# Look-ahead distances for scores, bias add and exp in the raw-Bass causal attention pipeline, including the hand-over between query tiles

A Trainium2 kernel in raw Bass, reviewed for correctness before it was run.

## The reference

~~~python
import numpy as np
import jax
import jax.numpy as jnp
def _softmax(x, axis=-1):
    return jax.nn.softmax(x, axis=axis)
def _gelu(x):
    return jax.nn.gelu(x, approximate=True)
def _silu(x):
    return jax.nn.silu(x)
def _sigmoid(x):
    return jax.nn.sigmoid(x)
def _layernorm(x, axis=-1, eps=1e-05):
    m = jnp.mean(x, axis=axis, keepdims=True)
    v = jnp.var(x, axis=axis, keepdims=True)
    return (x - m) / jnp.sqrt(v + eps)
def _scatter_add(tgt, idx, src, axis=0):
    return tgt.at[idx].add(src)
def _segment_sum(src, seg, n):
    return jax.ops.segment_sum(src, seg, n)
kernel_name = 'mk_cond_resid_d1_seqx_r2_9c6411'
def setup_inputs(seed: int=0):
    np.random.seed(seed)
    _w = jnp.asarray
    def _rec_inputs():
        import jax
        import jax.numpy as jnp
        _rk = jax.random.key(seed)
        x = -0.0002928 + 1 * jax.random.normal(jax.random.fold_in(_rk, 1), (2, 2048, 512), jnp.float32)
        _lenS = 2048 - jax.random.randint(jax.random.fold_in(_rk, 7), (2,), 0, max(1, 2048 // 4) + 1, jnp.int32)
        _lenS2 = 2048 - jax.random.randint(jax.random.fold_in(_rk, 8), (2,), 0, max(1, 2048 // 4) + 1, jnp.int32)
        fside_16xSxS_0 = -5.72187e-05 + 0.999849 * jax.random.normal(jax.random.fold_in(_rk, 11), (16, 2048, 2048), jnp.float32)
        cond_64 = -0.0265395 + 0.99382 * jax.random.normal(jax.random.fold_in(_rk, 13), (2, 64), jnp.float32)
        _validS = jnp.arange(2048)[None, :] < _lenS[:, None]
        _validS2 = jnp.arange(2048)[None, :] < _lenS2[:, None]
        _causal = jnp.tril(jnp.ones((2048, 2048), dtype=bool))
        mask_BxS_bk0 = jnp.logical_not(jnp.broadcast_to(_validS[:, :], (2, 2048)))
        return (x, fside_16xSxS_0, cond_64, mask_BxS_bk0)
    x, fside_16xSxS_0, cond_64, mask_BxS_bk0 = _rec_inputs()
    def _L0_cond_setup():
        import jax, jax.numpy as jnp
        import numpy as np
        B, N, DIM, H, DH = (2, 1024, 512, 16, 64)
        INNER = H * DH
        EPS = 1e-05
        def layernorm(x, g):
            mean = jnp.mean(x, axis=-1, keepdims=True)
            var = jnp.var(x, axis=-1, keepdims=True)
            return (x - mean) * jax.lax.rsqrt(var + EPS) * g
        key = jax.random.key(seed)
        ks = jax.random.split(key, 10)
        x = jax.random.normal(ks[0], (B, N, DIM), dtype=jnp.float32)
        attn_bias = jax.random.normal(ks[1], (H, N, N), dtype=jnp.float32)
        mask = jax.random.randint(ks[2], (B, N), 0, 2).astype(bool)
        g_in = jnp.ones((DIM,), dtype=jnp.float32)
        null_attn_bias = jax.random.normal(ks[3], (H,), dtype=jnp.float32)
        null_kv = jax.random.normal(ks[4], (2, DH), dtype=jnp.float32)
        Wq = jax.random.normal(ks[5], (DIM, INNER), dtype=jnp.float32) * 0.02
        Wkv = jax.random.normal(ks[6], (DIM, 2 * DH), dtype=jnp.float32) * 0.02
        Wo = jax.random.normal(ks[7], (INNER, DIM), dtype=jnp.float32) * 0.02
        g_out = jnp.ones((DIM,), dtype=jnp.float32)
        return {'x': x, 'attn_bias': attn_bias, 'mask': mask, 'g_in': g_in, 'null_attn_bias': null_attn_bias, 'null_kv': null_kv, 'Wq': Wq, 'Wkv': Wkv, 'Wo': Wo, 'g_out': g_out}
    _L0_cond_all = _L0_cond_setup()
    _L0_cond_in = {k: v for k, v in _L0_cond_all.items() if k in ('g_in', 'null_attn_bias', 'Wq', 'Wkv', 'Wo', 'g_out')}
    del _L0_cond_all
    return {'x': x, 'fside_16xSxS_0': fside_16xSxS_0, 'cond_64': cond_64, 'mask_BxS_bk0': mask_BxS_bk0, 'L0_cond_g_in': _L0_cond_in['g_in'], 'L0_cond_null_attn_bias': _L0_cond_in['null_attn_bias'], 'L0_cond_Wq': _L0_cond_in['Wq'], 'L0_cond_Wkv': _L0_cond_in['Wkv'], 'L0_cond_Wo': _L0_cond_in['Wo'], 'L0_cond_g_out': _L0_cond_in['g_out']}
def reference(x, fside_16xSxS_0, cond_64, mask_BxS_bk0, L0_cond_g_in, L0_cond_null_attn_bias, L0_cond_Wq, L0_cond_Wkv, L0_cond_Wo, L0_cond_g_out):
    import jax
    import jax.numpy as jnp
    def _L0_cond_ref(x, attn_bias, mask, g_in, null_attn_bias, null_kv, Wq, Wkv, Wo, g_out):
        import jax, jax.numpy as jnp
        import numpy as np
        B, N, DIM, H, DH = (2, 1024, 512, 16, 64)
        INNER = H * DH
        EPS = 1e-05
        def layernorm(x, g):
            mean = jnp.mean(x, axis=-1, keepdims=True)
            var = jnp.var(x, axis=-1, keepdims=True)
            return (x - mean) * jax.lax.rsqrt(var + EPS) * g
        b, n, _ = x.shape
        scale = DH ** (-0.5)
        xn = layernorm(x, g_in)
        q = (xn @ Wq).reshape(b, n, H, DH).transpose(0, 2, 1, 3) * scale
        kv = xn @ Wkv
        k, v = (kv[..., :DH], kv[..., DH:])
        nk = jnp.broadcast_to(null_kv[0], (b, 1, DH))
        nv = jnp.broadcast_to(null_kv[1], (b, 1, DH))
        k = jnp.concatenate([nk, k], axis=1)
        v = jnp.concatenate([nv, v], axis=1)
        sim = jnp.einsum('bhid,bjd->bhij', q, k)
        null_col = jnp.broadcast_to(null_attn_bias[:, None, None], (H, n, 1))
        bias = jnp.concatenate([null_col, attn_bias], axis=-1)
        sim = sim + bias
        neg = -jnp.finfo(sim.dtype).max
        j = n + 1
        causal_mask = jnp.triu(jnp.ones((n, j), dtype=bool), k=j - n + 1)
        sim = jnp.where(causal_mask, neg, sim)
        mask_p = jnp.pad(mask, ((0, 0), (1, 0)), constant_values=True)
        sim = jnp.where(mask_p[:, None, None, :], sim, neg)
        attn = jax.nn.softmax(sim, axis=-1)
        out = jnp.einsum('bhij,bjd->bhid', attn, v)
        out = out.transpose(0, 2, 1, 3).reshape(b, n, INNER)
        out = out @ Wo
        return layernorm(out, g_out)
    x = x + _L0_cond_ref(x, fside_16xSxS_0, mask_BxS_bk0, L0_cond_g_in, L0_cond_null_attn_bias, cond_64, L0_cond_Wq, L0_cond_Wkv, L0_cond_Wo, L0_cond_g_out)
    return x
_drawn_inputs = setup_inputs
def setup_inputs(seed=0):
    import zlib
    import numpy as np
    out = dict(_drawn_inputs(seed))
    spreads = {'L0_cond_g_in': (1.0, 0.2), 'L0_cond_g_out': (1.0, 0.2)}
    factors = {}
    for name, (base, spread) in spreads.items():
        noise = np.random.default_rng([zlib.crc32(name.encode()), seed]).standard_normal(out[name].shape)
        drawn = base * np.exp(spread * noise) if base else spread * noise
        out[name] = jnp.asarray(drawn.astype(out[name].dtype))
    for name, factor in factors.items():
        out[name] = (out[name] * factor).astype(out[name].dtype)
    return out
~~~

## The kernel before

This version passed the check below.

Parts that the change does not touch are left out, as marked.

~~~python
from contextlib import ExitStack
import concourse.bass as bass
from concourse import mybir
F32 = mybir.dt.float32
F16 = mybir.dt.float16
ALU = mybir.AluOpType
ACT = mybir.ActivationFunctionType
AX_X = mybir.AxisListType.X
ABSMAX = bass.bass_isa.ReduceOp.absmax
P = 128
DH = 64
GROUP = 4
CHUNK = GROUP * P
EXP = 2 * CHUNK
AHEAD = 3
TP = 4
BODY = 8
EPS = 1e-5
FAR = 1e30
PSCALE = 16384.0
MASK_ONE, MASK_FAR = 32768.0, 60000.0
def cond_attention(nc, x, bias, cond, mask, g_in, null_bias, wq, wkv, wo, g_out, out):
    B, N, D = x.shape
    H = bias.shape[0]
    INNER = H * DH
    QT = N // P
    C = D // P
    CO = INNER // P
    STEPS = H * B
    TURNS = STEPS // BODY
    NSN = DH + H
    assert B == 2 and D == C * P and BODY == 4 * B and STEPS % BODY == 0
    with ExitStack() as ctx:
        def sb(name, shape, dt):
            return ctx.enter_context(nc.sbuf_tensor(name, shape, dt))
        def sem(name):
            return ctx.enter_context(nc.semaphore(name))
        ident = sb("ident", [P, P], F32)
        wqh = sb("wqh", [P, C, INNER], F16)
        wql = sb("wql", [P, C, INNER], F16)
        wkh = sb("wkh", [P, C, 2, DH], F16)
        wkl = sb("wkl", [P, C, 2, DH], F16)
        wvh = sb("wvh", [P, C, NSN], F16)
        wvl = sb("wvl", [P, C, NSN], F16)
        woh = sb("woh", [P, CO, D], F16)
        wol = sb("wol", [P, CO, D], F16)
        gcol = sb("gcol", [P, C], F32)
        gout = sb("gout", [P, D], F32)
        nv = sb("nv", [P, DH], F32)
        nb = sb("nb", [P, H], F32)
        maxes = sb("maxes", [P, 12], F32)
        allmax = sb("allmax", [P, 12], F32)
        sc = sb("sc", [P, 12], F32)
        powers = sb("powers", [P, 4], F32)
        k1 = sb("k1", [P, B, N], F16)
        k2 = sb("k2", [P, B, N], F16)
        v = sb("v", [P, QT, B, 2, DH], F16)
        xin = sb("xin", [P, B, D], F32)
        xres = sb("xres", [P, B, D], F32)
        xth = sb("xth", [P, C, B, P], F16)
        xtl = sb("xtl", [P, C, B, P], F16)
        qa = sb("qa", [P, 2, H, B, P], F16)
        qb = sb("qb", [P, 2, H, B, P], F16)
        st = sb("st", [P, B, 8], F32)
        xst = sb("xst", [P, B, 2], F32)
        yst = sb("yst", [P, B, 2], F32)
        bs = sb("bs", [P, 2 * N], F32)
        ps = sb("ps", [P, 4, N], F32)
        pth = sb("pth", [P, 4, GROUP * P], F16)
        ptl = sb("ptl", [P, 4, GROUP * P], F16)
        rowmin = sb("rowmin", [P, BODY, 4], F32)
        start = sb("start", [P, BODY], F32)
        nsn = sb("nsn", [P, 3, B, H], F32)
        negm = sb("negm", [P, 2, B, H], F32)
# ... lines 75 to 89 left out
        sp = ctx.enter_context(nc.psum_tensor("sp", [P, 2, CHUNK], F32))
        tp = ctx.enter_context(nc.psum_tensor("tp", [P, TP, 512], F32))
        op = ctx.enter_context(nc.psum_tensor("op", [P, 2, 512], F32))
        wq_in, wkv_in, wo_in = sem("wq_in"), sem("wkv_in"), sem("wo_in")
        small_in, mask_in = sem("small_in"), sem("mask_in")
        x_in, xres_in = sem("x_in"), sem("xres_in")
        bias_in = [sem(f"bias_in{k}") for k in range(4)]
        y_out = sem("y_out")
        ident_ready = sem("ident_ready")
        maxes_ready = sem("maxes_ready")
        allmax_ready = sem("allmax_ready")
        square_ready = sem("square_ready")
        root_ready = sem("root_ready")
        xvar_ready = sem("xvar_ready")
        xstd_ready = sem("xstd_ready")
        yvar_ready = sem("yvar_ready")
        ystd_ready = sem("ystd_ready")
        weights_ready = sem("weights_ready")
        dve_passed = sem("dve_passed")
        pool_passed = sem("pool_passed")
        dve_link = sem("dve_link")
        pool_link = sem("pool_link")
        xn_ready = sem("xn_ready")
        qb_ready = sem("qb_ready")
        unit_full = sem("unit_full")
        unit_high = sem("unit_high")
        unit_free = sem("unit_free")
        scores_full = sem("scores_full")
        biased = sem("biased")
        bias_ready = sem("bias_ready")
        start_ready = sem("start_ready")
        exp_done = sem("exp_done")
        pv_done = sem("pv_done")
        o_out = sem("o_out")
        null_shift = sem("null_shift")
        null_p = sem("null_p")
        den_ready = sem("den_ready")
        o_sum = sem("o_sum")
        att_ready = sem("att_ready")
        y_ready = sem("y_ready")
        def stand(eng, passed):
            eng.sem_inc(passed, 1)
        def bc(row, n):
            return row.rearrange("(a n) -> a n", a=1).broadcast_to([P, n])
        def span(i, n):
            return slice(i, i + n) if isinstance(i, int) else bass.ds(i, n)
        def blocks(t):
            return t + 1
        def groups(t):
            return [range(g, min(g + GROUP, t + 1)) for g in range(0, t + 1, GROUP)]
        def chunk(t, ck, width=CHUNK):
            return ck * width, min((ck + 1) * width, (t + 1) * P)
        def exps(t):
            return -(-(t + 1) * P // EXP)
        def bias_slots(t):
            return 4 if 4 * (t + 1) * P <= 2 * N else 2
        def early_edges(t):
            return -(-(AHEAD + 2 * len(groups(t))) // (B * len(groups(t))))
        def bias_row(t, h, a, e):
            at = (h % bias_slots(t)) * (2 * N // bias_slots(t))
            return bs[:, at + a:at + e]
        UX, UQ = B, H // 4
        UP = UX + UQ + 2
        UE = B * (CO // GROUP) + B
        pro_base, epi_base, loop_base, last_base = {0: 0}, {}, {}, {}
        pro_high, epi_high, loop_high, last_high = {0: 0}, {}, {}, {}
        u, hi, group_at, exp_at, bias_at = UP, UP, {}, {}, {}
        ngroup = nexp = 0
        uses = [0] * 4
        for t in range(QT):
            G = len(groups(t))
            loop_base[t], loop_high[t] = u, hi
            n = BODY * G * (TURNS - 1) + AHEAD
            u, hi = u + n, hi + n
            if t + 1 < QT:
                pro_base[t + 1], pro_high[t + 1] = u, hi
                u, hi = u + UP, hi + UP
            if t > 0:
                epi_base[t - 1], epi_high[t - 1] = u, hi
                u, hi = u + UE, hi + UE - B
            last_base[t], last_high[t] = u - n, hi - n
            u, hi = u + STEPS * G - n, hi + STEPS * G - n
            group_at[t], exp_at[t], bias_at[t] = ngroup, nexp, list(uses)
            ngroup += STEPS * G
            nexp += STEPS * exps(t)
            for k in range(bias_slots(t)):
                uses[k] += H // bias_slots(t)
        epi_base[QT - 1], epi_high[QT - 1] = u, hi
        def locate(t, it, f):
            G = len(groups(t))
            it, f = it + f // (BODY * G), f % (BODY * G)
            return it, f, f // G, f % G
        def here(it, f, t):
            return not isinstance(it, int) or locate(t, it, f)[0] < TURNS
        def unit_base(it, f, early, last):
            return early if not isinstance(it, int) or it < TURNS - 1 or f < AHEAD else last
        def unit_of(t, it, f):
            return unit_base(it, f, loop_base[t], last_base[t]) + BODY * len(groups(t)) * it + f
        def high_of(t, it, f):
            return unit_base(it, f, loop_high[t], last_high[t]) + BODY * len(groups(t)) * it + f
        def slot_of(t, it, f):
            return (unit_base(it, f, loop_base[t], last_base[t]) + f) % TP
        def group_of(t, it, f):
            return group_at[t] + BODY * len(groups(t)) * it + f
        def tile_loop(eng, t, first, turn, between):
            first()
            if t == 0:
                turn(0)
            with eng.Fori(int(t == 0), TURNS - 1) as it:
                turn(it)
            between()
            turn(TURNS - 1)
        def look_ahead(t, it, take, take_next):
            G = len(groups(t))
            ahead = AHEAD + 2 * G
            def at(f):
                if here(it, f + ahead, t):
                    take(*locate(t, it, f + ahead)[0:2])
                elif t + 1 < QT:
                    n = f + ahead - BODY * G
                    todo = 2 * len(groups(t + 1))
                    if n < todo:
                        take_next(n)
                    if f == BODY * G - 1:
                        for m in range(n + 1, todo):
                            take_next(m)
            return at
        block = ctx.enter_context(nc.Block())
        @block.sync
        def _(eng):
            eng.dma_start(wkv32, wkv.rearrange("(c p) n -> p c n", p=P)).then_inc(wkv_in, 16)
            eng.dma_start(wq32, wq.rearrange("(c p) n -> p c n", p=P)).then_inc(wq_in, 16)
            eng.dma_start(xin[:, :, :], x[:, 0:P, :].rearrange("b p d -> p b d")).then_inc(x_in, 16)
            eng.dma_start(wo32, wo.rearrange("(c p) n -> p c n", p=P)).then_inc(wo_in, 16)
            def load_bias(t, it, k):
                L, S, G = (t + 1) * P, bias_slots(t), len(groups(t))
                h = 4 * it + k
                if isinstance(it, int) and h < S:
                    if t > 0:
                        last = H - S + h if bias_slots(t - 1) == S else H - 1
                        eng.wait_ge(biased, group_at[t - 1] + len(groups(t - 1)) * B * (last + 1))
                else:
                    eng.wait_ge(biased, group_at[t] + G * B * (h - S + 1))
                eng.dma_start(bias_row(t, k, 0, L), bias[h, t * P:(t + 1) * P, 0:L]).then_inc(bias_in[k % S], 16)
            eng.wait_ge(weights_ready, 1)
            for t in range(QT):
                for k in range(2):
                    load_bias(t, 0, k)
                if t > 1:
                    eng.wait_ge(y_ready, B * (t - 1))
                    eng.dma_start(out[:, (t - 2) * P:(t - 1) * P, :].rearrange("b p d -> p b d"), y[:, :, :]
                                  ).then_inc(y_out, 16)
                if t + 1 < QT:
                    eng.wait_ge(unit_full, pro_base[t] + B)
                    eng.dma_start(xin[:, :, :], x[:, (t + 1) * P:(t + 2) * P, :].rearrange("b p d -> p b d")
                                  ).then_inc(x_in, 16)
                if t > 0:
                    eng.dma_start(xres[:, :, :], x[:, (t - 1) * P:t * P, :].rearrange("b p d -> p b d")
                                  ).then_inc(xres_in, 16)
                for k in range(2, 4):
                    load_bias(t, 0, k)
                with eng.Fori(1, TURNS) as it:
                    for k in range(4):
                        load_bias(t, it, k)
            for t in (QT - 1, QT):
                eng.wait_ge(y_ready, B * t)
                eng.dma_start(out[:, (t - 1) * P:t * P, :].rearrange("b p d -> p b d"), y[:, :, :]
                              ).then_inc(y_out, 16)
                if t < QT:
                    eng.dma_start(xres[:, :, :], x[:, t * P:(t + 1) * P, :].rearrange("b p d -> p b d")
                                  ).then_inc(xres_in, 16)
            eng.wait_ge(y_out, 16 * QT)
        @block.gpsimd
        def _(eng):
# ... lines 264 to 278 left out
            def inverse_std(a, eps):
                link(nc.gpsimd.tensor_scalar(a[:, :, 1], a[:, :, 1], eps, None, ALU.add))
                return nc.gpsimd.tensor_tensor(a[:, :, 1], a[:, :, 1], powers[:, 1:1 + B], ALU.pow)
            def x_std(t):
                eng.wait_ge(xvar_ready, t + 1)
                inverse_std(xst, EPS).then_inc(xstd_ready, 1)
            def edge(t, it, k):
                S = bias_slots(t)
# ... lines 287 to 294 left out
            def keep_maxima(t, it):
                eng.wait_ge(biased, group_of(t, it, BODY * len(groups(t))))
                ck = len(groups(t)) - 1
                return nc.gpsimd.tensor_copy(negm[:, t % 2, :, span(4 * it, 4)],
                                             rowmin[:, :, ck].rearrange("p (h b) -> p b h", b=B))
            def denominators(t):
# ... lines 301 to 304 left out
                link(nc.gpsimd.tensor_tensor(den[:, :, :], pn[:, :, :], rsum[:, r, 0, :, :], ALU.add))
                if exps(t) > 1:
                    link(nc.gpsimd.tensor_tensor(den[:, :, :], den[:, :, :], rsum[:, r, 1, :, :], ALU.add))
                nc.gpsimd.tensor_scalar(den[:, :, :], den[:, :, :], PSCALE, None, ALU.mult).then_inc(den_ready, 1)
                for b in range(B):
# ... lines 310 to 314 left out
                    if b + 1 < B:
                        link(ins)
                    else:
                        ins.then_inc(o_sum, 1)
            def rows_out(t):
# ... lines 320 to 333 left out
            first_bias(0)
            for t in range(QT):
                def first():
                    if t + 1 < QT:
                        x_std(t + 1)
                def turn(it):
                    for k in range(early_edges(t), 4):
                        edge(t, it, k)
                    if not isinstance(it, int) or it < TURNS - 1:
                        keep_maxima(t, it)
                        null_starts(t, it + 1)
                        for k in range(early_edges(t)):
                            edge(t, it + 1, k)
                    else:
                        link(keep_maxima(t, it))
                        if t + 1 < QT:
                            first_bias(t + 1)
                def between():
# ... lines 352 to 354 left out
                tile_loop(eng, t, first, turn, between)
            denominators(QT - 1)
            rows_out(QT - 1)
        @block.tensor
        def _(eng):
# ... lines 360 to 362 left out
            def products(dst, pairs):
                for i, (a, m) in enumerate(pairs):
                    ins = nc.tensor.matmul(dst, a, m, start=i == 0, stop=i == len(pairs) - 1, skip_group_check=True)
                return ins
            def prologue(t):
                u0 = pro_base[t]
# ... lines 369 to 399 left out
            def epilogue(t):
# ... lines 401 to 412 left out
                for b in range(B):
                    unit(un)
                    eng.wait_ge(unit_free, u0 + (b + 1) * (CO // GROUP))
                    products(tp[:, un % TP, 0:D],
                             [(a[:, b, c, :], w[:, c, :])
                              for c in range(CO) for a, w in ((ath, woh), (ath, wol), (atl, woh))]
                             ).then_inc(unit_full, 1)
                    un += 1
            def scores(t, it, f):
                it, f, j, ck = locate(t, it, f)
                h = 4 * it + j // 2
                a, e = chunk(t, ck)
                n = group_of(t, it, f)
                if not isinstance(n, int) or n > 1:
                    eng.wait_ge(biased, n - 1)
                dst = sp[:, f % 2, 0:e - a]
                nc.tensor.matmul(dst, qa[:, t % 2, h, j % 2, :], k1[:, j % 2, a:e], start=True, stop=False,
                                 skip_group_check=True)
                nc.tensor.matmul(dst, qb[0:DH + 1, t % 2, h, j % 2, :], k2[0:DH + 1, j % 2, a:e], start=False,
                                 stop=True, skip_group_check=True).then_inc(scores_full, 1)
            def turn_p(t, it, f):
                it, f, j, g = locate(t, it, f)
                unit(unit_of(t, it, f))
                if g % 2 == 0:
                    eng.wait_ge(exp_done, exp_at[t] + exps(t) * (BODY * it + j) + g // 2 + 1)
                for i, kb in enumerate(groups(t)[g]):
                    ins = nc.tensor.transpose(tp[:, slot_of(t, it, f), i * P:(i + 1) * P],
                                              ps[:, j % 4, kb * P:(kb + 1) * P], ident[:, :])
                ins.then_inc(unit_full, 1)
            def times_v(t, it, f):
                it, f, j, g = locate(t, it, f)
                eng.wait_ge(unit_free, unit_of(t, it, f) + 1)
                if g == 0 and j % 4 == 0:
                    n = t * (STEPS // 4) + 2 * it + j // 4
                    if not isinstance(n, int) or n > 1:
                        eng.wait_ge(o_out, n - 1)
                dst = op[:, j // 4, (j % 4) * DH:(j % 4 + 1) * DH]
                for i, kb in enumerate(groups(t)[g]):
                    a = slice(i * P, (i + 1) * P)
                    nc.tensor.matmul(dst, pth[:, f % 4, a], v[:, kb, j % 2, 0, :], start=kb == 0, stop=False,
                                     skip_group_check=True)
                    nc.tensor.matmul(dst, pth[:, f % 4, a], v[:, kb, j % 2, 1, :], start=False, stop=False,
                                     skip_group_check=True)
                    ins = nc.tensor.matmul(dst, ptl[:, f % 4, a], v[:, kb, j % 2, 0, :], start=False, stop=kb == t,
                                           skip_group_check=True)
                ins.then_inc(pv_done, 1)
            eng.wait_ge(ident_ready, 1)
            prologue(0)
            for t in range(QT):
                G = len(groups(t))
                if t == 0:
                    eng.wait_ge(qb_ready, 1)
                    eng.wait_ge(unit_free, pro_base[0] + UP)
                    for n in range(2 * G):
                        scores(0, 0, n)
                def first():
                    for f in range(AHEAD):
                        turn_p(t, 0, f)
                        scores(t, 0, 2 * G + f)
                def next_scores(n):
                    if n == 0:
                        eng.wait_ge(qb_ready, t + 2)
                        eng.wait_ge(unit_free, pro_base[t + 1] + UP)
                    scores(t + 1, 0, n)
                def turn(it):
                    ahead = look_ahead(t, it, lambda it, f: scores(t, it, f), next_scores)
                    for f in range(BODY * G):
                        if here(it, f + AHEAD, t):
                            turn_p(t, it, f + AHEAD)
                        ahead(f)
                        times_v(t, it, f)
                def between():
                    if t + 1 < QT:
                        prologue(t + 1)
                    if t > 0:
                        epilogue(t - 1)
                tile_loop(eng, t, first, turn, between)
            epilogue(QT - 1)
        @block.scalar
        def _(eng):
            def small(dst, src):
                eng.dma_start(dst, src).then_inc(small_in, 16)
            small(gcol[:, :], g_in)
            small(nk[:, :], bc(cond[0], DH))
            small(nv[:, :], bc(cond[1], DH))
            small(nb[:, :], bc(null_bias, H))
            small(gout[:, :], bc(g_out, D))
            eng.dma_start(mask8[DH:DH + 1, :, :], mask.rearrange("(a b) n -> a b n", a=1)).then_inc(mask_in, 16)
            def high(dst, src, scale=1.0):
                return nc.scalar.activation(dst, src, ACT.Copy, scale=scale)
            def prologue(t):
                u0, n = pro_base[t], pro_base[t]
                for b in range(B):
                    eng.wait_ge(unit_full, n + 1)
                    high(xth[:, :, b, :], tp[:, n % TP, :].rearrange("p (c q) -> p c q", c=C)).then_inc(unit_high, 1)
                    n += 1
                for i in range(UQ):
                    eng.wait_ge(unit_full, n + 1)
                    for odd in range(2):
                        ins = high(qa[0:DH, t % 2, 4 * i + odd:4 * i + odd + 3:2, :, :],
                                   tp[DH * odd:DH * odd + DH, n % TP, :].rearrange("p (m b q) -> p m b q", m=2, b=B))
                    ins.then_inc(unit_high, 1)
                    n += 1
                eng.wait_ge(unit_full, n + 1)
                high(k1[:, :, t * P:(t + 1) * P], tp[:, n % TP, 0:B * P].rearrange("p (b q) -> p b q", b=B)
                     ).then_inc(unit_high, 1)
                n += 1
                eng.wait_ge(unit_full, n + 1)
                high(v[:, t, :, 0, :], tp[:, n % TP, 0:B * P].rearrange("p (b q) -> p b q", b=B)[:, :, 0:DH]
                     ).then_inc(unit_high, 1)
            def null_weights(t):
                eng.wait_ge(null_shift, t + 1)
                nc.scalar.activation(pn[:, :, :], pn[:, :, :], ACT.Exp).then_inc(null_p, 1)
            def epilogue(t):
                n = epi_base[t]
                for b in range(B):
                    for c0 in range(0, CO, GROUP):
                        eng.wait_ge(unit_full, n + 1)
                        high(ath[:, b, c0:c0 + GROUP, :], tp[:, n % TP, :].rearrange("p (c q) -> p c q", c=GROUP)
                             ).then_inc(unit_high, 1)
                        n += 1
            def exp(t, it, j, c):
                it, j = it + j // BODY, j % BODY
                G, h = len(groups(t)), 4 * it + j // 2
                if c == 0:
                    eng.wait_ge(biased, group_of(t, it, G * (j + 1)))
                a, e = chunk(t, c, EXP)
                nc.scalar.activation(ps[:, j % 4, a:e], ps[:, j % 4, a:e], ACT.Exp, bias=rowmin[:, j, G - 1:G],
                                     scale=-1.0, accum_out=rsum[:, t % 2, c, j % 2, span(h, 1)]
                                     ).then_inc(exp_done, 1)
            def p_high(t, it, f):
                it, f, j, g = locate(t, it, f)
                eng.wait_ge(unit_full, unit_of(t, it, f) + 1)
                n = group_of(t, it, f)
                if not isinstance(n, int) or n > 3:
                    eng.wait_ge(pv_done, n - 3)
                w = len(groups(t)[g]) * P
                high(pth[:, f % 4, 0:w], tp[:, slot_of(t, it, f), 0:w], PSCALE).then_inc(unit_high, 1)
            def take_o(t, it, j):
                eng.wait_ge(pv_done, group_of(t, it, len(groups(t)) * (j + 1)))
                h = 4 * it + 2 * (j // 4)
                for b in range(B):
                    ins = high(att[:, t % 2, b, span(h, 2), :],
                               op[:, j // 4, 0:4 * DH].rearrange("p (h b d) -> p h b d", h=2, b=B)[:, :, b, :])
                ins.then_inc(o_out, 1)
            prologue(0)
            for t in range(QT):
                G = len(groups(t))
                if t == 0:
                    for c in range(exps(0)):
                        exp(0, 0, 0, c)
                def group(it, f):
                    it, f, j, g = locate(t, it, f)
                    if g % 2 == 0 and here(it, f + G, t):
                        exp(t, it, j + 1, g // 2)
                    p_high(t, it, f)
                def first():
                    for f in range(AHEAD):
                        group(0, f)
                def turn(it):
                    last = isinstance(it, int) and it == TURNS - 1
                    for f in range(BODY * G):
                        if here(it, f + AHEAD, t):
                            group(it, f + AHEAD)
                        if last and t + 1 < QT and f == 6 * G + len(groups(t + 1)) - 3:
                            for c in range(exps(t + 1)):
                                exp(t + 1, 0, 0, c)
                        if f == 4 * G + 1:
                            take_o(t, it, 3)
                    take_o(t, it, 7)
                def between():
                    if t > 0:
                        null_weights(t - 1)
                    if t + 1 < QT:
                        prologue(t + 1)
                    if t > 0:
                        epilogue(t - 1)
                tile_loop(eng, t, first, turn, between)
            null_weights(QT - 1)
            epilogue(QT - 1)
        @block.vector
        def _(eng):
            links = [0]
            def link(ins):
                links[0] += 1
                ins.then_inc(dve_link, 1)
                eng.wait_ge(dve_link, links[0])
            def low(dst, src, hi_half, scale=1.0):
                return nc.vector.scalar_tensor_tensor(out=dst, in0=src, scalar=scale, in1=hi_half, op0=ALU.mult,
                                                      op1=ALU.subtract)
            def setup():
                nc.vector.memset(maxes[:, :], 0.0)
                nc.vector.memset(rowmin[:, :, :], 0.0)
                eng.wait_ge(small_in, 16 * 5)
                eng.wait_ge(wkv_in, 16)
                for c in range(C):
                    nc.vector.tensor_scalar(wkv32[:, c, :], wkv32[:, c, :], gcol[:, c:c + 1], None, ALU.mult)
                eng.wait_ge(wq_in, 16)
                for c in range(C):
                    ins = nc.vector.tensor_scalar(wq32[:, c, :], wq32[:, c, :], gcol[:, c:c + 1], None, ALU.mult)
                link(ins)
                for c in range(C):
                    ins = nc.vector.scalar_tensor_tensor(
                        out=tmp[:, c, :].rearrange("p (h d) -> p h d", d=DH),
                        in0=wq32[:, c, :].rearrange("p (h d) -> p h d", d=DH), scalar=DH ** -0.5,
                        in1=nk[:, :].unsqueeze(1).broadcast_to([P, H, DH]), op0=ALU.mult, op1=ALU.mult)
                link(ins)
                for c in range(C):
                    ins = nc.vector.tensor_reduce(wn32[:, c, :], tmp[:, c, :].rearrange("p (h d) -> p h d", d=DH),
                                                  AX_X, ALU.add)
                link(ins)
                def largest(k, a):
                    nc.vector.tensor_reduce(maxes[:, k:k + 1], a, mybir.AxisListType.XY, ALU.max)
                    return nc.vector.tensor_reduce(maxes[:, 6 + k:7 + k], a, mybir.AxisListType.XY, ALU.min)
                largest(0, wq32)
                largest(1, wkv32[:, :, 0:DH])
                largest(2, wkv32[:, :, DH:2 * DH])
                largest(3, wn32)
                eng.wait_ge(wo_in, 16)
# ... lines 632 to 634 left out
                def col(k):
                    return sc[:, k:k + 1]
                link(nc.vector.scalar_tensor_tensor(out=allmax[:, 0:6], in0=allmax[:, 0:6], scalar=1e-18,
                                                    in1=allmax[:, 6:12], op0=ALU.max, op1=ALU.max))
# ... lines 639 to 676 left out
            def moments(dst, b, src):
                link(nc.vector.bn_stats(st[:, b, 0:6], src))
                return nc.vector.bn_aggr(dst[:, b, :], st[:, b, 0:6])
            def moments_x(t):
                eng.wait_ge(x_in, 16 * (t + 1))
# ... lines 682 to 717 left out
            def epilogue(t):
                eng.wait_ge(den_ready, t + 1)
                link(nc.vector.reciprocal(den[:, :, :], den[:, :, :]))
                eng.wait_ge(o_sum, t + 1)
                nc.vector.tensor_tensor(att[:, t % 2, :, :, :], att[:, t % 2, :, :, :],
                                        den[:, :, :].unsqueeze(3).broadcast_to([P, B, H, DH]), ALU.mult
                                        ).then_inc(att_ready, 1)
                n, h = epi_base[t], epi_high[t]
                for b in range(B):
                    for c0 in range(0, CO, GROUP):
                        eng.wait_ge(unit_high, h + 1)
                        low(atl[:, b, c0:c0 + GROUP, :], tp[:, n % TP, :].rearrange("p (c q) -> p c q", c=GROUP),
                            ath[:, b, c0:c0 + GROUP, :]).then_inc(unit_free, 1)
                        n, h = n + 1, h + 1
                if t > 0:
                    eng.wait_ge(y_out, 16 * t)
                for b in range(B):
                    eng.wait_ge(unit_full, n + b + 1)
                    ins = moments(yst, b, tp[:, (n + b) % TP, 0:D])
                ins.then_inc(yvar_ready, 1)
                eng.wait_ge(ystd_ready, t + 1)
                for b in range(B):
                    nc.vector.tensor_scalar(y[:, b, :], tp[:, (n + b) % TP, 0:D], yst[:, b, 0:1], yst[:, b, 1:2],
                                            ALU.subtract, ALU.mult).then_inc(unit_free, 1)
            def add_bias(t, it, f):
                it, f, j, ck = locate(t, it, f)
                n = group_of(t, it, f)
                eng.wait_ge(scores_full, n + 1)
                if ck == 0:
                    if j % 2 == 0:
                        eng.wait_ge(bias_ready, H * t + 4 * it + j // 2 + 1)
                    if j == 0:
                        eng.wait_ge(start_ready, TURNS * t + it + 1)
                    least = start[:, j:j + 1]
                else:
                    eng.wait_ge(biased, n)
                    least = rowmin[:, j, ck - 1:ck]
                stand(eng, dve_passed)
                a, e = chunk(t, ck)
                nc.vector.tensor_tensor_reduce(ps[:, j % 4, a:e], sp[:, f % 2, 0:e - a], bias_row(t, j // 2, a, e),
                                               -1.0, least, ALU.add, ALU.min, rowmin[:, j, ck:ck + 1]
                                               ).then_inc(biased, 1)
            def p_low(t, it, f):
                it, f, j, g = locate(t, it, f)
                eng.wait_ge(unit_high, high_of(t, it, f) + 1)
                w = len(groups(t)[g]) * P
                low(ptl[:, f % 4, 0:w], tp[:, slot_of(t, it, f), 0:w], pth[:, f % 4, 0:w], PSCALE
                    ).then_inc(unit_free, 1)
            setup()
            moments_x(0)
            norm_x(0)
            prologue(0)
            for t in range(QT):
                G = len(groups(t))
                if t == 0:
                    for n in range(2 * G):
                        add_bias(0, 0, n)
                def first():
                    if t + 1 < QT:
                        moments_x(t + 1)
                    for f in range(AHEAD):
                        p_low(t, 0, f)
                        add_bias(t, 0, 2 * G + f)
                    if t + 1 < QT:
                        norm_x(t + 1)
                def turn(it):
                    ahead = look_ahead(t, it, lambda it, f: add_bias(t, it, f), lambda n: add_bias(t + 1, 0, n))
                    for f in range(BODY * G):
                        if here(it, f + AHEAD, t):
                            p_low(t, it, f + AHEAD)
                        ahead(f)
                def between():
                    if t + 1 < QT:
                        prologue(t + 1)
                    if t > 0:
                        epilogue(t - 1)
                tile_loop(eng, t, first, turn, between)
            epilogue(QT - 1)
_INS = ['x', 'fside_16xSxS_0', 'cond_64', 'mask_BxS_bk0', 'L0_cond_g_in', 'L0_cond_null_attn_bias', 'L0_cond_Wq',
        'L0_cond_Wkv', 'L0_cond_Wo', 'L0_cond_g_out']
def kernel(**inputs):
    import numpy as np
    import concourse.bacc as bacc
    from concourse.bass_utils import run_bass_kernel_spmd
    nc = bacc.Bacc("TRN2", target_bir_lowering=False, num_devices=1)
    arrays, args = {}, []
    for name in _INS:
        a = np.ascontiguousarray(inputs[name])
        if name == 'L0_cond_g_in':
            a = np.ascontiguousarray(a.reshape(-1, P).T)
        arrays[f"in_{name}"] = a
        args.append(nc.dram_tensor(f"in_{name}", a.shape, mybir.dt.from_np(a.dtype), kind="ExternalInput").ap())
    out = nc.dram_tensor("out", arrays["in_x"].shape, F32, kind="ExternalOutput").ap()
    cond_attention(nc, *args, out)
    r = run_bass_kernel_spmd(nc, [arrays], core_ids=[0])
    return r.results[0]["out"]
~~~

## The change

The change lets the Tensor and Vector engines run the score matmuls and bias add further ahead: `scored(t)` replaces `2 * G` and gives up to two extra chunks, capped at `3 * G + 1` so that `ps` still suffices. On the Scalar engine each group now evacuates its transposed probabilities before it issues the look-ahead exp. Tiles with one group per step run exp two steps ahead through `lead(t)`. The early bias edges and the point where the next tile's first exps are issued are recomputed from the new distances.

~~~diff
--- before.py
+++ after.py
@@ -12,8 +12,9 @@
 GROUP = 4
 CHUNK = GROUP * P
 EXP = 2 * CHUNK
 AHEAD = 3
+SCORES_AHEAD = 2
 TP = 4
 BODY = 8
 EPS = 1e-5
 FAR = 1e30
@@ -140,12 +141,17 @@
         def chunk(t, ck, width=CHUNK):
             return ck * width, min((ck + 1) * width, (t + 1) * P)
         def exps(t):
             return -(-(t + 1) * P // EXP)
+        def lead(t):
+            return 2 if len(groups(t)) == 1 else 1
+        def scored(t):
+            G = len(groups(t))
+            return min(2 * G + SCORES_AHEAD, 3 * G + 1)
         def bias_slots(t):
             return 4 if 4 * (t + 1) * P <= 2 * N else 2
         def early_edges(t):
-            return -(-(AHEAD + 2 * len(groups(t))) // (B * len(groups(t))))
+            return -(-(AHEAD + scored(t)) // (B * len(groups(t))))
         def bias_row(t, h, a, e):
             at = (h % bias_slots(t)) * (2 * N // bias_slots(t))
             return bs[:, at + a:at + e]
         UX, UQ = B, H // 4
@@ -200,15 +206,15 @@
             between()
             turn(TURNS - 1)
         def look_ahead(t, it, take, take_next):
             G = len(groups(t))
-            ahead = AHEAD + 2 * G
+            ahead = AHEAD + scored(t)
             def at(f):
                 if here(it, f + ahead, t):
                     take(*locate(t, it, f + ahead)[0:2])
                 elif t + 1 < QT:
                     n = f + ahead - BODY * G
-                    todo = 2 * len(groups(t + 1))
+                    todo = scored(t + 1)
                     if n < todo:
                         take_next(n)
                     if f == BODY * G - 1:
                         for m in range(n + 1, todo):
@@ -462,14 +468,14 @@
                 G = len(groups(t))
                 if t == 0:
                     eng.wait_ge(qb_ready, 1)
                     eng.wait_ge(unit_free, pro_base[0] + UP)
-                    for n in range(2 * G):
+                    for n in range(scored(0)):
                         scores(0, 0, n)
                 def first():
                     for f in range(AHEAD):
                         turn_p(t, 0, f)
-                        scores(t, 0, 2 * G + f)
+                        scores(t, 0, scored(t) + f)
                 def next_scores(n):
                     if n == 0:
                         eng.wait_ge(qb_ready, t + 2)
                         eng.wait_ge(unit_free, pro_base[t + 1] + UP)
@@ -554,30 +560,33 @@
                 for b in range(B):
                     ins = high(att[:, t % 2, b, span(h, 2), :],
                                op[:, j // 4, 0:4 * DH].rearrange("p (h b d) -> p h b d", h=2, b=B)[:, :, b, :])
                 ins.then_inc(o_out, 1)
+            def first_exps(t):
+                for j in range(lead(t)):
+                    for c in range(exps(t)):
+                        exp(t, 0, j, c)
             prologue(0)
             for t in range(QT):
                 G = len(groups(t))
                 if t == 0:
-                    for c in range(exps(0)):
-                        exp(0, 0, 0, c)
+                    first_exps(0)
                 def group(it, f):
+                    p_high(t, it, f)
                     it, f, j, g = locate(t, it, f)
-                    if g % 2 == 0 and here(it, f + G, t):
-                        exp(t, it, j + 1, g // 2)
-                    p_high(t, it, f)
+                    if g % 2 == 0 and here(it, f + lead(t) * G, t):
+                        exp(t, it, j + lead(t), g // 2)
                 def first():
                     for f in range(AHEAD):
                         group(0, f)
                 def turn(it):
                     last = isinstance(it, int) and it == TURNS - 1
                     for f in range(BODY * G):
                         if here(it, f + AHEAD, t):
                             group(it, f + AHEAD)
-                        if last and t + 1 < QT and f == 6 * G + len(groups(t + 1)) - 3:
-                            for c in range(exps(t + 1)):
-                                exp(t + 1, 0, 0, c)
+                        if last and t + 1 < QT and f == min(
+                                BODY * G - AHEAD - scored(t) + lead(t + 1) * len(groups(t + 1)), BODY * G - 1):
+                            first_exps(t + 1)
                         if f == 4 * G + 1:
                             take_o(t, it, 3)
                     take_o(t, it, 7)
                 def between():
@@ -769,16 +778,16 @@
             prologue(0)
             for t in range(QT):
                 G = len(groups(t))
                 if t == 0:
-                    for n in range(2 * G):
+                    for n in range(scored(0)):
                         add_bias(0, 0, n)
                 def first():
                     if t + 1 < QT:
                         moments_x(t + 1)
                     for f in range(AHEAD):
                         p_low(t, 0, f)
-                        add_bias(t, 0, 2 * G + f)
+                        add_bias(t, 0, scored(t) + f)
                     if t + 1 < QT:
                         norm_x(t + 1)
                 def turn(it):
                     ahead = look_ahead(t, it, lambda it, f: add_bias(t, it, f), lambda n: add_bias(t + 1, 0, n))
~~~

## The check

The check is the build for the chip, then a run in the instruction-level simulator with its race detector on. The run must end, and the outputs must be finite and agree with the reference within bounds. The ways it can end:

A. it passes
B. a data race: two accesses to the same memory (SBUF, PSUM or DRAM) that nothing orders, a PSUM bank conflict among them
C. a semaphore race: a wait that different increments can meet, or an increment or clear that is not ordered with a wait and can change what the wait sees
D. deadlock or hang: instructions wait on each other for ever, whether the build finds the cycle, the simulator stops, or the run times out
E. NaN or inf turns up in an output or on the way
F. wrong values: finite, but they differ from the reference by more than the check allows
G. a read of memory that was never written or still holds another tile's data, or an access out of bounds
H. the build refuses the kernel: no space, an operand or instruction that the hardware rules do not allow, or a check of the builder such as low-precision accumulation
I. the chip stops the program with an error

## The review, before the run

The sizes are QT=16, STEPS=32, TURNS=4 and G=ceil((t+1)/4). `scored` is 4, 6, 8, 10 for G=1..4. `lead` is 2 for G=1 and otherwise 1. `exps` is 1 for t≤7 and 2 for t≥8.

**`ps` reuse (4 slots).** `add_bias(m)` follows `p_low(m - scored)` on the Vector engine. That implies `turn_p(m - scored)` finished, through `unit_full` and `unit_high`. The old data is read by `turn_p(m - 4G)`, so `scored <= 4G` is needed: 4≤4, 6≤8, 8≤12, 10≤16. Across tiles the condition is `scored(t) <= 4G + j(G'-G)`, which also holds. Safe.

**`sp` (2 slots).** `eng.wait_ge(biased, n - 1)` still covers group n-2, and every tile has an even number of groups. Safe.

**`rowmin`, `start`.** The next turn's j=0 waits on `start_ready`, which follows `keep_maxima`. Each `rowmin` column is reused eight steps later, after its exp. Safe.

**Pool edges.** `early_edges` becomes 4, 3, 2, 2. The order of edges within a tile does not change. At a tile change, k=2 (and k=3) for t≤7 needs sync to pass `y_ready` and `unit_full`. Both are met by the previous tile's `between`. With two bias slots (t≥8) only k=0,1 are early. No cycle.

**Deadlock in the steady state.** exp(j) needs `add_bias` up to G(j+1)-1, hence `p_high` up to Gj+G-1-scored. It is issued after `p_high((j-lead)G)`, so `scored >= G(1+lead)-1` is needed: 4≥2, 6≥3, 8≥5, 10≥7. `p_high(f)` needs exp of its own step, issued `lead` steps earlier. Safe.

**`exp_done` counts.** This place deserves the least trust. `turn_p` waits for `exp_at[t] + exps(t) * (BODY * it + j) + g // 2 + 1`. That is right only if the Scalar engine issues every exp of tile t before any exp of tile t+1.

The last exp of tile t, step 7, is issued by group index 6G+2(exps-1) when lead=1, so at f = that minus 3. For G=1 (lead=2) it is index 5, f=2. `first_exps(t + 1)` runs after `group` at f = 8G - 3 - scored(t) + lead(t+1)·G'.

- G=1: last exp at f=2, `first_exps` at 3. Fine.
- G=2: last exp at 9, `first_exps` at 9 or 10. Fine.
- G=4: last exp at 23, `first_exps` at 23, later in the same iteration. Fine.
- G=3 to 4 (t=11): both at 17. Fine.
- G=3 to 3 (t=8, 9, 10): the last exp is `exp(t, 3, 7, 1)`, issued by group 20 at f=17. `first_exps` is at 24-3-8+3 = 16. **Out of order.**

The old formula `6 * G + len(groups(t + 1)) - 3` gave 18 there.

In tile 8 the Scalar order becomes exp(8; 7, c=0) as number 63, exp(9; 0, c=0) as 64, exp(9; 0, c=1) as 65, `p_high(20)`, then exp(8; 7, c=1) as 66. `turn_p` for step 7, g=2 (index 23) waits for 64. Tile 9's first exp meets that count.

The transpose of `ps[:, 3, 1024:1152]` on the Tensor engine is then unordered with the in-place activation on those bytes.

Other edges do not rescue it. The slot wait should cover only `p_low(19)`, given four `tp` slots. The preceding `scores(9, 0, 6)` waits for `add_bias(9, 0, 4)`, which implies `p_low(20)` and `p_high(20)`. The missing exp comes just after `p_high(20)` on the Scalar queue. Nothing the Tensor engine has waited for includes its completion.

In practice the exp is short (128 to 384 columns) and probably lands first, so the values may well be right. A race detector that follows the increment meeting each wait should report it. All `exp_done` increments come from one in-order engine, so the count is met by a definite increment, and the fault is a data race on `ps`. Tile 9's own waits (65, 66) are still met by its own exps or later.

Shapes, dtypes, initialisation and numerics are unchanged.

Chances: A 0.13, B 0.75, C 0.04, D 0.03, E 0.01, F 0.02, G 0.01, H 0.01, I 0.00.

Forecast: B

## The result

The version failed with a data race.

~~~text
RaceCondition: Single-core race (core 0)
READ(ps) without proper synchronization with prior op WRITE(ps) which is Activation instruction #1107, but this READ is only synchronized with Activation instructions through #1106.
Prior Instruction I-25635 : ACT Activation out=[dt.float32@ps_set+7168:[[8192, 128], [1, 128]], dt.float32@rsum_set+63:[[128, 128], [1, 1]]] in=[dt.float32@ps_set+7168:[[8192, 128], [1, 128]], dt.float32@rowmin_set+30:[[32, 128], [1, 1]], -1, 0] func=ActivationFunctionType.Exp  update:S[exp_done]++1
Current Instruction I-11049 :  PE Matmult wait:S[exp_done]>=320 out=[dt.float32@tp_set+1536:[[2048, 128], [1, 128]]] in=[dt.float32@ident_set:[[128, 128], [1, 128]], dt.float32@ps_set+7168:[[8192, 128], [1, 128]]] start_tensor_calc=True stop_tensor_calc=True is_transpose=True tile_size=(128, 128) tile_position=(0, 0)  update:S[unit_full]++1
~~~

## The repair

A later version passed the same check. Against the failing version:

~~~diff
--- before.py
+++ after.py
@@ -559,38 +559,42 @@
                 h = 4 * it + 2 * (j // 4)
                 for b in range(B):
                     ins = high(att[:, t % 2, b, span(h, 2), :],
                                op[:, j // 4, 0:4 * DH].rearrange("p (h b d) -> p h b d", h=2, b=B)[:, :, b, :])
                 ins.then_inc(o_out, 1)
             def first_exps(t):
                 for j in range(lead(t)):
                     for c in range(exps(t)):
                         exp(t, 0, j, c)
+            def next_exps(t):
+                G = len(groups(t))
+                own = (BODY - lead(t)) * G - 1 - AHEAD
+                with_bias = BODY * G - AHEAD - scored(t) + lead(t + 1) * len(groups(t + 1))
+                return min(max(own, with_bias), BODY * G - 1)
             prologue(0)
             for t in range(QT):
                 G = len(groups(t))
                 if t == 0:
                     first_exps(0)
                 def group(it, f):
                     p_high(t, it, f)
                     it, f, j, g = locate(t, it, f)
                     if g % 2 == 0 and here(it, f + lead(t) * G, t):
                         exp(t, it, j + lead(t), g // 2)
                 def first():
                     for f in range(AHEAD):
                         group(0, f)
                 def turn(it):
                     last = isinstance(it, int) and it == TURNS - 1
                     for f in range(BODY * G):
                         if here(it, f + AHEAD, t):
                             group(it, f + AHEAD)
-                        if last and t + 1 < QT and f == min(
-                                BODY * G - AHEAD - scored(t) + lead(t + 1) * len(groups(t + 1)), BODY * G - 1):
+                        if last and t + 1 < QT and f == next_exps(t):
                             first_exps(t + 1)
                         if f == 4 * G + 1:
                             take_o(t, it, 3)
                     take_o(t, it, 7)
                 def between():
                     if t > 0:
                         null_weights(t - 1)
                     if t + 1 < QT:
                         prologue(t + 1)
~~~

## Which parts matter

Each of these was run through the same check:

- only the part of the repair at lines 568 to 568 (from `prologue(0)`) of the failing version: failed with a data race, as before

## Why

The fault is the new trigger for the next tile's first exps on the Scalar engine:

`if last and t + 1 < QT and f == min(BODY * G - AHEAD - scored(t) + lead(t + 1) * len(groups(t + 1)), BODY * G - 1):`

It places `first_exps(t + 1)` by when the next tile's biased scores become available. It does not ask whether tile t has issued all of its own exps.

`turn_p` depends on that order. It waits for `exp_at[t] + exps(t) * (BODY * it + j) + g // 2 + 1`. This is a count of exps, and it names the right one only if no exp of tile t+1 is issued before the exp of tile t that it stands for.

The message decodes to one place:

- `ps_set+7168` is 3·2048 + 1024, so slot 3 from column 1024. A width of 128 ends at column 1152, which is tile 8.
- `rowmin_set+30` is 7·4 + 2, so step 7 with G = 3.
- `rsum_set+63` is 32 + 16 + 15, so second exp half, odd step, head 15. The late writer is therefore exp(8, 3, 7, 1).
- The wait for 320 is 256 + 2·31 + 1 + 1. That is `turn_p` of tile 8, last turn, step 7, g = 2, or group index 23.

In tile 8, `scored` is 8 and `lead` is 1, and tile 9 also has three groups. The trigger is 24 − 3 − 8 + 3 = 16. The last exp of tile 8 is issued by `group` for index 6·3 + 2 = 20, which runs at f = 17.

Leaving out `p_high` for index 19, which sits between the first two entries, the Scalar queue therefore holds, in order:

1. exp(8; 7, c=0), which brings `exp_done` to 319.
2. Tile 9's two first exps, which bring it to 320 and 321.
3. `p_high` for index 20.
4. exp(8; 7, c=1), which brings it to 322.

The wait for 320 is met by tile 9's exp, and the transpose may read `ps[:, 3, 1024:1152]` while the in-place exp still writes it.

The message says the reader is synchronized through Activation #1106, one before the writer. That fits `p_high` for index 20. On the Tensor engine, `scores(9, 0, 6)` precedes group 23's transposes, with only `times_v` for index 19 between them, which waits for no more than `p_low(19)`. It waits for `add_bias(9, 0, 4)`, which follows `p_low(20)` on the Vector engine, which waits for `p_high(20)`. Nothing in this chain covers the next Scalar instruction.

By the same arithmetic, tiles 9 and 10 have the same disorder. The message shown is about tile 8.

The repair computes `own = (BODY - lead(t)) * G - 1 - AHEAD`, the f at which the last group whose look-ahead step still lies in tile t is handled (for odd G that group issues the tile's last exp; for even G the last exp comes one group earlier). It then takes `min(max(own, with_bias), BODY * G - 1)`. For G = 3 this gives max(17, 16) = 17. `group` runs earlier in the same trip, so exp(8; 7, c=1) is queued first and becomes number 320. This restores the order that the count assumes, so it is a cure and does not merely quiet the detector.

The working lines are `own`, the `max`, and the call `f == next_exps(t)`. `with_bias` is the first argument of the old `min` under a name. The run that added only the part at line 568, the helper with no caller, failed as before, so the definition alone does nothing. The call without the helper was not run.

The new bound also moves the trigger in tiles 4 to 6 from 9 to 10 and in tiles 12 to 14 from 23 to 24. By the count, their exps were already in order, so those shifts are not part of the cure. No run separates them.

## On a chip

It is a real hazard on a chip: the Trainium skill's architecture overview says that engines run in parallel and that unsynchronized access to the same memory is a real hazard, so the transpose could take biased scores in place of their exponentials. The exp sits directly behind an instruction that the Tensor engine has already waited for through several steps, so it may usually land first. How often it would lose was not run.

## The review in hindsight

The forecast was right, and the message confirms the exact place: tile 8, step 7, second half, `ps[:, 3, 1024:1152]`, read by the transpose of group index 23.

The deciding step was to state what the `exp_done` wait silently requires, namely "every exp of tile t before any exp of tile t+1". The review then computed both trigger points for each pairing of group counts. Only 3 to 3 came out reversed, 16 against 17, while neighbouring cases tied or had slack.

The review also followed the other edges as far as `p_high(20)` and found the late exp just behind it, which fits the "through #1106" of the message. Choosing B over C held up; the review's ground was that all increments come from one in-order queue. No real flaw shows. The remark that the values may well be right remains unproven.

## What to carry to other kernels

A wait on a running count names a particular instruction only while the producer issues its increments in the assumed order. When a change moves one producer's work earlier across a phase boundary, write down the issue position of the last old item and the first new item, and compare them for every pairing of sizes that can follow each other. Here equal positions kept the order because of code order within the trip, one pairing was off by a single trip, and the producer being one in-order queue gave no protection.
